# A change to a kernel

A Trainium2 kernel in raw Bass. Each change is traced through the code before it is run; then its result is given, and at the end why.

## The inputs

From the reference program:

~~~python
kernel_name = 'mk_perceiver_d1_seqx_r4_1ae3d5'
~~~

The reference program's inputs, by name, type and shape:

~~~text
x: float32 [2, 64, 256]
ctx_1024: float32 [2, 1024, 256]
L0_xattn_Wq: float32 [256, 1024]
L0_xattn_Wkv: float32 [256, 2048]
L0_xattn_null_key: float32 [64]
L0_xattn_null_value: float32 [64]
L0_xattn_Wout: float32 [1024, 256]
L0_xattn_bout: float32 [256]
L0_attn_Wq: float32 [256, 256]
L0_attn_Wk: float32 [256, 256]
L0_attn_Wv: float32 [256, 512]
L0_attn_Wg: float32 [256, 512]
L0_attn_Wgk1: float32 [256, 16]
L0_attn_Wgk2: float32 [16, 256]
L0_attn_bgk2: float32 [256]
L0_attn_Wo: float32 [512, 256]
L0_attn_g_norm_weight: float32 [128]
L0_ffn_wg: float32 [256, 8]
L0_ffn_fc1_w: float32 [8, 1024, 256]
L0_ffn_fc1_b: float32 [8, 1024]
L0_ffn_fc2_w: float32 [8, 1024, 256]
L0_ffn_fc2_b: float32 [8, 256]
L0_ffn_ln_gamma: float32 [256]
L0_ffn_ln_beta: float32 [256]
~~~

## The kernel

This version passes the check below. Parts that the changes do not touch are left out, as marked.

~~~python
from contextlib import ExitStack
import numpy as np
import concourse.bass as bass
from concourse import mybir
F32 = mybir.dt.float32
F32R = mybir.dt.float32r
BF16 = mybir.dt.bfloat16
F16 = mybir.dt.float16
U32 = mybir.dt.uint32
ALU = mybir.AluOpType
ACT = mybir.ActivationFunctionType
AX = mybir.AxisListType
P = 128
B, S, D = 2, 64, 256
NK = 1024
H, DH = 16, 64
INNER = H * DH
DC = D // P
CK = 256
NC = NK // CK
KT = CK // P
G = 2
HG = H // G
PG = HG // 2
NPAIR = H // 2
PK = PG // KT
LH, LDK, LDV, LR = 4, 64, 128, 16
UNIT = 1024.0
SCORE_SCALE = DH ** -0.5 / UNIT ** 2
LEVELS = [32, 16, 8, 4, 2, 1]
NL = len(LEVELS)
GATE_NORM = 16.0
E, FH = 8, 1024
FC = FH // P
N_TOK = B * S
CAP = 2 * int(1.25 * ((N_TOK + E - 1) // E))
SLOTS = 64
LN_EPS = 1e-5
GATE_EPS = 1.1920929e-07
assert B * S == P and CAP <= SLOTS
C_EYE, C_ONES, C_STRICT, C_IOTA8, C_FIRST, C_MASK, C_DECAY, C_SLOT = 0, 128, 256, 384, 392, 400, 784, 1552
C_WIDTH = C_SLOT + E * SLOTS
def shape_constants():
    c = np.zeros((P, C_WIDTH), np.float32)
    t = np.arange(P)
    c[:, C_EYE:C_EYE + P] = np.eye(P)
    c[:, C_STRICT:C_STRICT + P] = t[:, None] < t[None, :]
    c[:, C_ONES:C_ONES + P] = 1.0
    c[:, C_IOTA8:C_IOTA8 + E] = np.arange(E)
    c[:, C_FIRST:C_FIRST + E] = np.arange(E) * SLOTS + 1
    for n, half in enumerate(LEVELS):
        block, right = t // (2 * half), t // half % 2 == 1
        edge = block * 2 * half + half
        cols = t[right]
        same = block[:, None] == block[None, cols]
        c[:, C_MASK + n * 64:C_MASK + (n + 1) * 64] = same & ~right[:, None]
        u, at = t[:, None], t[None, :]
        in_right = (u >= edge[None, :]) & (u <= at)
        in_left = (u > at) & (u < edge[None, :])
        c[:, C_DECAY + n * P:C_DECAY + (n + 1) * P] = np.where(right[None, :], in_right, in_left)
    c[:, C_SLOT:] = np.arange(1, E * SLOTS + 1)
    return c
def block_kernel(nc, a, out):
    with ExitStack() as whole:
        def sem(name):
            return whole.enter_context(nc.semaphore(name))
        def alloc(stack, name, shape, dt=F32):
            return stack.enter_context(nc.sbuf_tensor(name, shape, dt))
        ps = whole.enter_context(nc.psum_tensor("ps", [P, 8, 512], F32))
        def keep(name, shape, dt=F32):
            return alloc(whole, name, shape, dt)
        const = keep("const", [P, C_WIDTH])
        eye = const[:, C_EYE:C_EYE + P]
        strict = const[:, C_STRICT:C_STRICT + P]
        ones = const[:, C_ONES:C_ONES + P]
        iota8 = const[:, C_IOTA8:C_IOTA8 + E]
        first_slot = const[:, C_FIRST:C_FIRST + E]
        slot_no = const[:, C_SLOT:C_SLOT + E * SLOTS]
        minus_half = keep("minus_half", [P, LH])
        warmer = keep("warmer", [P, 512], BF16)
        strict_b = keep("strict_b", [P, P], BF16)
        ones_b = keep("ones_b", [P, P], BF16)
        x0 = keep("x0", [P, D])
        x1 = keep("x1", [P, D])
        x2 = keep("x2", [P, D])
        xn = keep("xn", [P, D])
        xnT = keep("xnT", [P, DC, P])
# ... lines 88 to 91 left out
        stat = keep("stat", [P, 4, 16])
        w_lq = keep("w_lq", [P, DC, LH * LDK])
        w_lk = keep("w_lk", [P, DC, LH * LDK])
        w_lv = keep("w_lv", [P, DC, LH * LDV])
        w_lg = keep("w_lg", [P, DC, LH * LDV])
# ... lines 97 to 102 left out
        attn_a = ExitStack()
# ... lines 104 to 113 left out
        NE = 4
# ... lines 115 to 118 left out
        null_k = alloc(attn_a, "null_k", [P, P])
        null_kt = alloc(attn_a, "null_kt", [P, P])
        qT = alloc(attn_a, "qT", [P, NPAIR, P])
        alloc(attn_a, "rest_of_seven_experts", [P, 5888])
        attn_b = ExitStack()
        w_v = alloc(attn_b, "w_v", [P, DC, INNER])
        w_out = alloc(attn_b, "w_out", [P, FC, D])
# ... lines 126 to 138 left out
        lin = ExitStack()
        lqT = alloc(lin, "lqT", [P, 2, 2, P])
        lkT = alloc(lin, "lkT", [P, 2, P])
        lowT = alloc(lin, "lowT", [32, P])
        gate = alloc(lin, "gate", [P, 4, LH * LDK])
        lv = alloc(lin, "lv", [P, LH * LDV])
        silu = alloc(lin, "silu", [P, 2, LH * LDV])
        decay_p1 = alloc(lin, "decay_p1", [P, 4, P])
        decay_rest = alloc(lin, "decay_rest", [P, 2, NL - 4, P])
        kx = alloc(lin, "kx", [P, 2, NL, P])
        qx = alloc(lin, "qx", [P, 2, NL, 2, P])
        att = alloc(lin, "att", [P, LH, P])
        lo = qx[:].rearrange("p j n r t -> p (j n r t)").rearrange("p (k d) -> p k d", d=LH * LDV)
        loT = decay_p1
        lstat = alloc(lin, "lstat", [P, 4, LH])
        lin.close()
        moe = whole
        top = alloc(moe, "top", [P, E])
# ... lines 157 to 178 left out
        ld_x = sem("ld_x")
        ld_eye = sem("ld_eye")
        ld_const = sem("ld_const")
        null_sums = sem("null_sums")
        null_values = sem("null_values")
        half_ready = sem("half_ready")
        warmer_ready = sem("warmer_ready")
# ... lines 186 to 199 left out
        rstd_ready = sem("rstd_ready")
        xn_ready = sem("xn_ready")
        xnT_psum = sem("xnT_psum")
# ... lines 203 to 242 left out
        qk_ready = sem("qk_ready")
        v_psum = sem("v_psum")
        v_ready = sem("v_ready")
        g_psum = sem("g_psum")
        gln_ready = sem("gln_ready")
        g_ready = sem("g_ready")
        dec_psum = sem("dec_psum")
        dec_ready = sem("dec_ready")
        dec_copy = sem("dec_copy")
        lk_ready = sem("lk_ready")
        gtanh_ready = sem("gtanh_ready")
        kx_ready = sem("kx_ready")
        kx_pool = sem("kx_pool")
        gain_ready = sem("gain_ready")
        own_psum = sem("own_psum")
        qx_ready = sem("qx_ready")
        lev_psum = sem("lev_psum")
        att_ready = sem("att_ready")
        lo_psum = sem("lo_psum")
        sq_ready = sem("sq_ready")
        ms_ready = sem("ms_ready")
        lr_ready = sem("lr_ready")
        lo_ready = sem("lo_ready")
# ... lines 266 to 293 left out
        NU = len(units)
        STEPS = NU * KT
        AHEAD = KT + 1
        def mix_bank(half, g):
            return 2 * half + g
        K_BANK, S_BANK = 4, 6
        NULL_BANK = (3, 0)
        Y_BANK = (2, 5)
        def den_bank(g):
            return (4, 6)[g]
        def value_bank(g):
            return (5, 7)[g]
        def w_k_piece(w, i):
            return w[:, i // KT, :, (i % KT) * PK * P:(i % KT + 1) * PK * P]
        block = whole.enter_context(nc.Block())
        @block.sync
        def _(sp):
            def load_ctxT(n):
                if n >= 2:
                    if n == 2:
                        sp.wait_ge(first_ready, 1)
                    else:
                        sp.wait_ge(ctxT_ready, n - 2)
                cols = slice(n * CK, (n + 1) * CK)
                sp.dma_start(stage_t[:, n % 2], a["ctxT"][:, cols].rearrange("(c p) n -> p c n", p=P)).then_inc(ld_ctxT[n], 16)
            def load_ctx(n):
                if n >= 2:
                    sp.wait_ge(ctx_ready, n - 1)
                rows = slice(n * CK, (n + 1) * CK)
                sp.dma_start(stage_n[:, n % 2], a["ctx"][rows].rearrange("(t p) d -> p t d", p=P)).then_inc(ld_ctx[n], 16)
            def load_wk(i):
                sp.dma_start(w_k_piece(w_k_stage, i),
                             a["Wkv"][:, i * PK * P:(i + 1) * PK * P].rearrange("(c p) n -> p c n", p=P)).then_inc(ld_wk[i], 16)
            def chunked(name, p=P):
                return a[name].rearrange("(c p) n -> p c n", p=p)
            def in_each_row(name):
                return a[name].rearrange("(o d) -> o d", o=1).broadcast_to([P, a[name].shape[0]])
            sp.dma_start(x0[:], a["x"]).then_inc(ld_x, 16)
            sp.dma_start(const[:, 0:C_STRICT], a["const"][:, 0:C_STRICT]).then_inc(ld_eye, 16)
            load_wk(0)
            load_ctxT(0)
            for half in range(2):
                cols = slice(half * 512, (half + 1) * 512)
                sp.dma_start(w_q[:, :, cols], chunked("Wq")[:, :, cols]).then_inc(ld_wq[half], 16)
            load_wk(1)
            sp.dma_start(null_k[:], a["null_k"]).then_inc(ld_null, 16)
# ... lines 340 to 343 left out
            load_ctxT(1)
            load_ctx(1)
            sp.dma_start(const[:, C_STRICT:], a["const"][:, C_STRICT:]).then_inc(ld_const, 16)
            sp.dma_start(bout[:], in_each_row("bout")).then_inc(ld_small, 16)
            sp.dma_start(gamma[:], in_each_row("gamma")).then_inc(ld_small, 16)
            sp.dma_start(beta[:], in_each_row("beta")).then_inc(ld_small, 16)
            sp.dma_start(gnorm[:], in_each_row("gnorm")).then_inc(ld_small, 16)
            sp.dma_start(b1[:], a["b1"]).then_inc(ld_small, 16)
            def spread_queries(g):
                sp.wait_ge(q_low, g + 1)
                for r in range(2):
                    for half in range(2):
                        sp.dma_start(q_two[64 * half:64 * half + 64, g, r],
                                     q_split[64 * r:64 * r + 64, g]).then_inc(ld_q[g], 16)
            spread_queries(0)
            spread_queries(1)
            for e in range(E):
                half = SLOTS * (e % 2)
                sp.dma_start(b2[half:half + SLOTS, e // 2, :],
                             a["b2"][e:e + 1, :].broadcast_to([SLOTS, D])).then_inc(ld_small, 16)
            sp.dma_start(w_v[:], a["Wkv"][:, INNER:2 * INNER].rearrange("(c p) n -> p c n", p=P)).then_inc(ld_wv, 16)
            sp.dma_start(w_out[:], chunked("Wout")).then_inc(ld_wv, 16)
# ... lines 366 to 378 left out
            for e in range(E):
# ... lines 380 to 384 left out
                if e == 2:
                    sp.wait_ge(mix_done, STEPS)
                    sp.wait_ge(esum_ready, STEPS)
                if e == 7:
                    sp.wait_ge(wo_psum, 1)
                sp.dma_start(w1[e][:], a["fc1T"][e].rearrange("(c p) n -> p c n", p=P)).then_inc(ld_exp[e], 16)
                sp.dma_start(w2[e][:], a["fc2"][e].rearrange("(c p) n -> p c n", p=P)).then_inc(ld_exp[e], 16)
# ... lines 392 to 395 left out
        def _(pool):
            nc.gpsimd.memset(warmer[:], 0.5).then_inc(warmer_ready, 1)
            nc.gpsimd.memset(minus_half[:], -0.5).then_inc(half_ready, 1)
            pool.wait_ge(half_ready, 1)
            def low_part(dst, full, high):
                return nc.gpsimd.tensor_tensor(dst, full, high.bitcast(F32), ALU.subtract)
            def low_wk(i):
                pool.wait_ge(wk_high, i + 1)
                low_part(w_k_piece(w_k_l, i), w_k_piece(w_k_stage, i), w_k_piece(w_k_h, i)).then_inc(wk_ready[i], 1)
            def low_ctxT(n):
                pool.wait_ge(ctxT_high, n)
                low_part(ctxT_l[:, n % 2], stage_t[:, n % 2], ctxT_h[:, n % 2]).then_inc(ctxT_ready, 1)
            def low_ctx(n):
                pool.wait_ge(ctx_high, n + 1)
                low_part(ctx_l[:, n % 2], stage_n[:, n % 2], ctx_h[:, n % 2]).then_inc(ctx_ready, 1)
            for n in range(3):
                pool.wait_ge(var_ready, n + 1)
                nc.gpsimd.tensor_tensor(stat[:, n, 9:10], stat[:, n, 8:9], minus_half[:, 0:1], ALU.pow).then_inc(rstd_ready, 1)
                if n == 0:
# ... lines 415 to 421 left out
                    for r in range(2):
                        row = slice(64 * r, 64 * r + 1)
                        heads = ex_sum[row].rearrange("p (j r) b q -> p r j (b q)", r=2)[:, r]
                        nc.gpsimd.tensor_copy(heads, null_ex[row]).then_inc(null_sums, 1)
                    pool.wait_ge(null_sums, 2)
                    low_ctx(0)
                    for n in range(1, B * NC):
                        low_ctx(n)
                        if n + 1 < B * NC:
                            low_ctxT(n + 1)
                    pool.wait_ge(ld_null_v, 16)
                    nc.gpsimd.tensor_scalar(null_ex[:], null_ex[:], null_v[:], None, ALU.mult).then_inc(null_values, 1)
                    pool.wait_ge(ld_const, 16)
                    nc.gpsimd.tensor_copy(strict_b[:], strict).then_inc(triangle_ready, 1)
                    nc.gpsimd.tensor_copy(ones_b[:], ones).then_inc(triangle_ready, 1)
                    pool.wait_ge(wo_psum, 1)
                    nc.gpsimd.memset(lowT[:], 1.0).then_inc(zero_ready, 1)
                    nc.gpsimd.memset(lqT[:], 0.0).then_inc(zero_ready, 1)
                if n == 1:
                    pool.wait_ge(lk_ready, 1)
                    for pair, first, last in ((1, 0, 4), (0, 4, NL), (1, 4, NL)):
                        pool.wait_ge(dec_copy, 1 if first == 0 else 2)
                        dec = decay_p1[:] if first == 0 else decay_rest[:, pair]
                        nc.gpsimd.tensor_tensor(kx[:, pair, first:last], dec,
                                                lkT[:, pair].unsqueeze(1).broadcast_to([P, last - first, P]),
                                                ALU.mult).then_inc(kx_pool, 1)
                    pool.wait_ge(ms_ready, 1)
                    nc.gpsimd.tensor_tensor(lstat[:, 2], lstat[:, 1], minus_half[:], ALU.pow).then_inc(lr_ready, 1)
                if n == 2:
                    nc.gpsimd.memset(hT[:], 0.0).then_inc(zero_ready, 1)
            pool.wait_ge(var_ready, 4)
            nc.gpsimd.tensor_tensor(stat[:, 3, 9:10], stat[:, 3, 8:9], minus_half[:, 0:1], ALU.pow).then_inc(rstd_ready, 1)
        @block.scalar
        def _(act):
            seq = [0]
            def link(ins):
                seq[0] += 1
                ins.then_inc(act_seq, 1)
                act.wait_ge(act_seq, seq[0])
            def copy(dst, src, done):
                nc.scalar.activation(dst, src, ACT.Copy).then_inc(done, 1)
            def split_wk(i):
                act.wait_ge(ld_wk[i], 16)
                copy(w_k_piece(w_k_h, i), w_k_piece(w_k_stage, i), wk_high)
# ... lines 466 to 516 left out
            link(nc.scalar.activation(gate[:, 1], gate[:, 0], ACT.Exp, scale=-1.0))
            nc.scalar.activation(gate[:, 2], gate[:, 1], ACT.Ln, bias=1.0).then_inc(gln_ready, 1)
            act.wait_ge(qk_psum, 1)
            copy(lkT[:], ps[:, 5, 0:2 * P].rearrange("p (j t) -> p j t", j=2), lk_ready)
            def decay_exp(dst, bank, done):
                nc.scalar.activation(dst, ps[:, bank], ACT.Exp, scale=1.0 / GATE_NORM).then_inc(done, 1)
            act.wait_ge(dec_psum, 1)
            decay_exp(ps[:, 6], 6, dec_ready)
            act.wait_ge(dec_psum, 2)
            decay_exp(decay_p1[:].rearrange("p l t -> p (l t)"), 7, dec_copy)
            decay_exp(ps[:, 7], 7, dec_ready)
            act.wait_ge(dec_psum, 3)
            decay_exp(decay_rest[:].rearrange("p j l t -> p (j l t)"), 2, dec_copy)
            decay_exp(ps[:, 2], 2, dec_ready)
            act.preload_act_table_set("exp_and_others")
            act.wait_ge(v_psum, 1)
            copy(lv[:], ps[:, 4], v_ready)
            act.wait_ge(g_psum, 1)
            nc.scalar.activation(silu[:, 0], ps[:, 5], ACT.Tanh, scale=0.5).then_inc(gtanh_ready, 1)
            for h in range(LH):
                act.wait_ge(lo_psum, h // 2 + 1)
                nc.scalar.activation(lo[:, 0, h * LDV:(h + 1) * LDV],
                                     ps[:, 2 + h // 2, (h % 2) * LDV:(h % 2 + 1) * LDV], ACT.Square,
                                     accum_out=lstat[:, 0, h:h + 1]).then_inc(sq_ready, 1)
            for half in range(2):
                act.wait_ge(loT_psum, half + 1)
                copy(loT[:, 2 * half:2 * half + 2], ps[:, 6 + half, 0:2 * P].rearrange("p (c t) -> p c t", t=P), loT_ready)
            act.wait_ge(xnT_psum, 3)
            copy(xnT[:], ps[:, 0, 0:DC * P].rearrange("p (c t) -> p c t", c=DC), xnT_ready)
            act.wait_ge(below_ready, 1)
# ... lines 547 to 568 left out
        def _(dve):
            V = nc.vector
            seq = [0]
            def link(ins):
                seq[0] += 1
                ins.then_inc(dve_seq, 1)
                dve.wait_ge(dve_seq, seq[0])
            def norm_stats(n, src):
                link(V.bn_stats(stat[:, n, 0:6], src))
                link(V.bn_aggr(stat[:, n, 6:8], stat[:, n, 0:6]))
                V.tensor_scalar(stat[:, n, 8:9], stat[:, n, 7:8], LN_EPS, None, ALU.add).then_inc(var_ready, 1)
            def normalise(n, dst, src):
                dve.wait_ge(rstd_ready, n + 1)
                return V.tensor_scalar(dst, src, stat[:, n, 6:7], stat[:, n, 9:10], ALU.subtract, ALU.mult)
            def low_part(dst, full, high):
                return V.tensor_tensor(dst, full, high.bitcast(F32), ALU.subtract)
            def split_wk(i):
                dve.wait_ge(wk_high, i + 1)
                low_part(w_k_piece(w_k_l, i), w_k_piece(w_k_stage, i), w_k_piece(w_k_h, i)).then_inc(wk_ready[i], 1)
            def high_ctxT(n):
                dve.wait_ge(ld_ctxT[n], 16)
                if n >= 2:
                    dve.wait_ge(k_psum, G * KT * (n - 1))
                V.tensor_copy(ctxT_h[:, n % 2], stage_t[:, n % 2]).then_inc(ctxT_high, 1)
            def high_ctx(n):
                dve.wait_ge(ld_ctx[n], 16)
                if n >= 2:
                    dve.wait_ge(mix_done, G * KT * (n - 1))
                V.tensor_copy(ctx_h[:, n % 2], stage_n[:, n % 2]).then_inc(ctx_high, 1)
            def split_queries(g):
                dve.wait_ge(q_tanh, g + 1)
                full = qT[:, PG * g:PG * (g + 1)]
                V.tensor_scalar(q_split[:, g, 0], full, UNIT, None, ALU.mult).then_inc(q_high, 1)
                dve.wait_ge(q_high, g + 1)
                V.scalar_tensor_tensor(out=q_split[:, g, 1], in0=full, scalar=UNIT, in1=q_split[:, g, 0], op0=ALU.mult,
                                       op1=ALU.subtract).then_inc(q_low, 1)
            def low_keys(kp):
                u, i = divmod(kp, KT)
                for r in range(2):
                    mine, other = slice(64 * r, 64 * r + 64), slice(64 - 64 * r, 128 - 64 * r)
                    dve.wait_ge(k_high, 2 * kp + r + 1)
                    V.scalar_tensor_tensor(out=keys[other, u % 2, PK * i:PK * (i + 1), r],
                                           in0=ps[mine, K_BANK + kp % 2].rearrange("p (j n) -> p j n", j=PK), scalar=UNIT,
                                           in1=keys[mine, u % 2, PK * i:PK * (i + 1), r], op0=ALU.mult,
                                           op1=ALU.subtract).then_inc(k_ready, 1)
            def evacuate(u):
                b, c, g = units[u]
                dve.wait_ge(mix_done, KT * (u + 1))
                for half in range(DC):
                    V.tensor_copy(mixT[:, half, HG * g:HG * (g + 1), b, :],
                                  ps[:, mix_bank(half, g)].rearrange("p (h q) -> p h q", q=S)).then_inc(mixT_ready, 1)
            def add_to_sum(s):
                b, c, g = units[s // KT]
                total = ex_sum[:, HG * g:HG * (g + 1), b, :]
                if s == 0:
                    dve.wait_ge(null_sums, 2)
                else:
                    dve.wait_ge(esum_ready, s)
                V.tensor_tensor(total, total, ps[:, S_BANK + s % 2].rearrange("p (h q) -> p h q", q=S),
                                ALU.add).then_inc(esum_ready, 1)
# ... lines 629 to 672 left out
            for g in range(G):
# ... lines 674 to 677 left out
                dve.wait_ge(share_ready, g + 1)
                V.tensor_tensor(mine, mine, share[:, g], ALU.mult).then_inc(o_ready, 1)
            dve.wait_ge(wo_psum, 1)
            norm_stats(1, ps[:, 2, 0:D])
            normalise(1, xn[:], ps[:, 2, 0:D]).then_inc(xn_ready, 1)
            V.tensor_copy(x1[:], ps[:, 2, 0:D]).then_inc(x1_ready, 1)
            dve.wait_ge(low_psum, 1)
            dve.wait_ge(zero_ready, 3)
            V.tensor_copy(lowT[0:LR], ps[0:LR, 3, 0:P]).then_inc(low_ready, 1)
            queries = ps[:, 1, 0:2 * P].rearrange("p (j t) -> p j t", j=2)
            def scaled_queries(r):
                rows = slice(64 * r, 64 * r + 64)
                V.tensor_scalar(lqT[rows, :, r, :], queries[rows], LDK ** -0.5, None, ALU.mult).then_inc(qk_ready, 1)
            dve.wait_ge(gln_ready, 1)
            V.scalar_tensor_tensor(out=gate[:, 3], in0=ps[:, 3, D:2 * D], scalar=0.0, in1=gate[:, 2], op0=ALU.min,
                                   op1=ALU.subtract).then_inc(g_ready, 1)
            dve.wait_ge(qk_psum, 1)
            scaled_queries(0)
            scaled_queries(1)
            dve.wait_ge(qk_ready, 2)
            dve.wait_ge(lk_ready, 1)
            def decayed_queries(pair, first, dec):
                count = dec.shape[1]
                V.tensor_tensor(qx[:, pair, first:first + count], dec.unsqueeze(2).broadcast_to([P, count, 2, P]),
                                lqT[:, pair].unsqueeze(1).broadcast_to([P, count, 2, P]), ALU.mult).then_inc(qx_ready, 1)
            def in_bank(bank):
                return ps[:, bank].rearrange("p (l t) -> p l t", t=P)
            dve.wait_ge(dec_ready, 1)
            V.tensor_tensor(kx[:, 0, 0:4], in_bank(6), lkT[:, 0].unsqueeze(1).broadcast_to([P, 4, P]),
                            ALU.mult).then_inc(kx_ready, 1)
            decayed_queries(0, 0, in_bank(6))
            dve.wait_ge(dec_ready, 2)
            decayed_queries(1, 0, in_bank(7))
            dve.wait_ge(dec_ready, 3)
            decayed_queries(0, 4, in_bank(2)[:, 0:2])
            decayed_queries(1, 4, in_bank(2)[:, 2:4])
            dve.wait_ge(own_psum, 1)
            V.tensor_tensor(att[:], ps[:, 0].rearrange("p (h t) -> p h t", t=P), eye.unsqueeze(1).broadcast_to([P, LH, P]),
                            ALU.mult).then_inc(att_ready, 1)
            for n, half in enumerate(LEVELS):
                dve.wait_ge(lev_psum, 1 + n // 2)
                at = 256 * (n % 2)
                src = ps[:, (1, 6, 7)[n // 2], at:at + 256].rearrange("p (h m l) -> p h m l", h=LH, l=half)
                mask = const[:, C_MASK + 64 * n:C_MASK + 64 * n + 64].bitcast(U32).rearrange("p (m l) -> p m l", l=half)
                mask = mask.unsqueeze(1).broadcast_to([P, LH, 64 // half, half])
                dst = att[:].rearrange("p h (m w l) -> p h m w l", w=2, l=half)[:, :, :, 1, :]
                dve.wait_ge(att_ready, n + 1)
                V.copy_predicated(dst, mask, src).then_inc(att_ready, 1)
            dve.wait_ge(gtanh_ready, 1)
            link(V.scalar_tensor_tensor(out=silu[:, 1], in0=silu[:, 0], scalar=1.0, in1=ps[:, 5], op0=ALU.add,
                                        op1=ALU.mult))
            V.tensor_tensor(lo[:, 1].rearrange("p (h d) -> p h d", d=LDV),
                            silu[:, 1].rearrange("p (h d) -> p h d", d=LDV),
                            gnorm[:].unsqueeze(1).broadcast_to([P, LH, LDV]), ALU.mult).then_inc(gain_ready, 1)
            dve.wait_ge(sq_ready, 4)
            V.tensor_scalar(lstat[:, 1], lstat[:, 0], 4.0 / LDV, 4.0 * LN_EPS, ALU.mult, ALU.add).then_inc(ms_ready, 1)
            dve.wait_ge(lr_ready, 1)
            dve.wait_ge(gain_ready, 1)
            for h in range(LH):
                V.scalar_tensor_tensor(out=lo[:, 2, h * LDV:(h + 1) * LDV],
                                       in0=ps[:, 2 + h // 2, (h % 2) * LDV:(h % 2 + 1) * LDV],
                                       scalar=lstat[:, 2, h:h + 1], in1=lo[:, 1, h * LDV:(h + 1) * LDV],
                                       op0=ALU.mult, op1=ALU.mult).then_inc(lo_ready, 1)
            dve.wait_ge(lw_psum, 1)
            norm_stats(2, ps[:, 4, 0:D])
            normalise(2, xn[:], ps[:, 4, 0:D]).then_inc(xn_ready, 1)
            V.tensor_tensor(x2[:], ps[:, 4, 0:D], beta[:], ALU.add).then_inc(x2_ready, 1)
            dve.wait_ge(xn_ready, 3)
            link(V.tensor_copy(xn_h[:], xn[:]))
            low_part(xn_l[:], xn[:], xn_h[:]).then_inc(xn_split, 1)
            dve.wait_ge(rl_psum, 1)
            logits = ps[:, 1, 0:E]
            link(V.max(top[:], logits))
            link(V.max_index(top_idx[:], top[:], logits))
            V.tensor_tensor(pick[:], iota8.unsqueeze(1).broadcast_to([P, 2, E]),
                            top_idx[:, 0:2].unsqueeze(2).broadcast_to([P, 2, E]), ALU.is_equal).then_inc(pick_ready, 1)
            V.tensor_scalar(below[:], top[:], top[:, 0:1], None, ALU.subtract).then_inc(below_ready, 1)
            dve.wait_ge(loc_psum, 1)
            places = ps[:, 2, 0:2 * E].rearrange("p (k e) -> p k e", k=2)
# ... lines 757 to 764 left out
            def one_hot(cols):
                link(V.tensor_scalar(onehot[:, cols], slot_no[:, cols], slot[:, 0:1], None, ALU.is_equal))
                V.scalar_tensor_tensor(out=onehot[:, cols], in0=slot_no[:, cols], scalar=slot[:, 1:2],
                                       in1=onehot[:, cols].bitcast(F32), op0=ALU.is_equal, op1=ALU.add).then_inc(oh_ready, 1)
# ... lines 769 to 778 left out
            def gated_one_hot():
                for k in range(2):
                    ins = V.tensor_scalar(gated[:, k], slot_no, slot[:, k:k + 1], gates[:, k:k + 1], ALU.is_equal,
                                          ALU.mult)
                link(ins)
                V.tensor_tensor(gated[:, 0], gated[:, 0], gated[:, 1], ALU.add).then_inc(gated_ready, 1)
# ... lines 785 to 802 left out
            def rows_out(n):
                dve.wait_ge(y_psum, n + 1)
                if n >= 2:
                    dve.wait_ge(c_psum, n - 1)
                V.scalar_tensor_tensor(out=ysb[:, n % 2], in0=ps[:, Y_BANK[n % 2], 0:D], scalar=0.5, in1=b2[:, n],
                                       op0=ALU.mult, op1=ALU.add).then_inc(y_ready, 1)
# ... lines 809 to 826 left out
        def _(pe):
            MM = nc.tensor.matmul
            def warm(n, bank):
                for _ in range(n):
                    MM(ps[:, bank], warmer[:, 0:P], warmer[:], start=True, stop=True)
            def transpose_xn(n):
                pe.wait_ge(xn_ready, n + 1)
                for c in range(DC):
                    last = nc.tensor.transpose(ps[:, 0, c * P:(c + 1) * P], xn[:, c * P:(c + 1) * P], eye)
                last.then_inc(xnT_psum, 1)
            def split_product(dst, lhs, rhs, start, stop):
                parts = [(0, 0), (0, 1), (1, 0)]
                for m, (i, j) in enumerate(parts):
                    last = MM(dst, lhs[i], rhs[j], start=start and m == 0, stop=stop and m == len(parts) - 1)
                return last
# ... lines 842 to 889 left out
            def denominators(g):
                pe.wait_ge(esum_ready, STEPS - (G - 1 - g) * KT)
                for j in range(PG):
                    for r in range(2):
                        h = HG * g + 2 * j + r
                        last = MM(ps[64 * r:64 * r + 64, den_bank(g), j * P:(j + 1) * P], ones[:, 0:DH],
                                  ex_sum[:, h].rearrange("p b q -> p (b q)"), start=True, stop=True)
                last.then_inc(den_psum, 1)
# ... lines 898 to 910 left out
            def output(g):
                if g == 0:
                    pe.wait_ge(x0_ready, 1)
                    pe.wait_ge(mixT_last, DC)
                    MM(ps[:, 2, 0:D], eye, x0[:], start=True, stop=False)
                pe.wait_ge(o_ready, g + 1)
                for n in range(4 * g, 4 * g + 4):
                    last = MM(ps[:, 2, 0:D], mixedT[:, n], w_out[:, n], start=False, stop=n == FC - 1)
                if g == G - 1:
                    last.then_inc(wo_psum, 1)
# ... lines 921 to 942 left out
            LAG = 2
# ... lines 944 to 960 left out
            output(0)
            output(1)
            warm(10, 7)
            transpose_xn(1)
            warm(2, 7)
            pe.wait_ge(xnT_ready, 2)
            pe.wait_ge(ld_lin, 16 * 8)
# ... lines 968 to 971 left out
            def query_or_key(w, weight, j):
                for c in range(DC):
                    last = MM(ps[:, (1, 5)[w], j * P:(j + 1) * P], weight[:, c, j * P:(j + 1) * P],
                              xnT[:, c], start=c == 0, stop=c == DC - 1)
                return last
            query_or_key(0, w_lq, 0)
            pe.wait_ge(low_ready, 1)
            MM(ps[:, 3, D:2 * D], lowT[0:LR + 1], w_gk2[0:LR + 1], start=True, stop=True).then_inc(logit_psum, 1)
            query_or_key(0, w_lq, 1)
            query_or_key(1, w_lk, 0)
            query_or_key(1, w_lk, 1).then_inc(qk_psum, 1)
            pe.wait_ge(g_ready, 1)
            for pair in range(2):
                MM(ps[:, 6 + pair], gate[:, 3, pair * P:(pair + 1) * P], const[:, C_DECAY:C_DECAY + 4 * P], start=True,
                   stop=True).then_inc(dec_psum, 1)
            for pair in range(2):
                last = MM(ps[:, 2, 2 * pair * P:2 * (pair + 1) * P], gate[:, 3, pair * P:(pair + 1) * P],
                          const[:, C_DECAY + 4 * P:C_DECAY + NL * P], start=True, stop=True)
            last.then_inc(dec_psum, 1)
            pe.wait_ge(qk_ready, 2)
            pe.wait_ge(lk_ready, 1)
            for pair in range(2):
                last = MM(ps[:, 0, 2 * pair * P:2 * (pair + 1) * P], lkT[:, pair], lqT[:, pair], start=True, stop=True)
            last.then_inc(own_psum, 1)
            def level(pair, n):
                half, at = LEVELS[n], 256 * (n % 2) + 128 * pair
                right = qx[:, pair, n].rearrange("p r (m w l) -> p r m w l", w=2, l=half)[:, :, :, 1, :]
                return MM(ps[:, (1, 6, 7)[n // 2], at:at + 128], kx[:, pair, n], right, start=True, stop=True)
            pe.wait_ge(kx_ready, 1)
            pe.wait_ge(qx_ready, 1)
            for n in range(4):
                level(0, n)
            MM(ps[:, 4], xnT[:, 0], w_lv[:, 0], start=True, stop=False)
            MM(ps[:, 4], xnT[:, 1], w_lv[:, 1], start=False, stop=True).then_inc(v_psum, 1)
            pe.wait_ge(kx_pool, 1)
            pe.wait_ge(qx_ready, 2)
            for n in range(4):
                last = level(1, n)
                if n % 2:
                    last.then_inc(lev_psum, 1)
            MM(ps[:, 5], xnT[:, 0], w_lg[:, 0], start=True, stop=False)
            for pair in range(2):
                pe.wait_ge(kx_pool, 2 + pair)
                pe.wait_ge(qx_ready, 3 + pair)
                for n in range(4, NL):
                    last = level(pair, n)
            last.then_inc(lev_psum, 1)
            MM(ps[:, 5], xnT[:, 1], w_lg[:, 1], start=False, stop=True).then_inc(g_psum, 1)
            pe.wait_ge(v_ready, 1)
            for h in range(LH):
                pe.wait_ge(att_ready, NL + 1)
                last = MM(ps[:, 2 + h // 2, (h % 2) * LDV:(h % 2 + 1) * LDV], att[:, h], lv[:, h * LDV:(h + 1) * LDV],
                          start=True, stop=True)
                if h % 2:
                    last.then_inc(lo_psum, 1)
            pe.wait_ge(x1_ready, 1)
            MM(ps[:, 4, 0:D], eye, x1[:], start=True, stop=False)
            warm(6, 0)
            for h in range(LH):
                pe.wait_ge(lo_ready, h + 1)
                last = nc.tensor.transpose(ps[:, 6 + h // 2, (h % 2) * P:(h % 2 + 1) * P], lo[:, 2, h * P:(h + 1) * P], eye)
                if h % 2:
                    last.then_inc(loT_psum, 1)
            for h in range(LH):
# ... lines 1036 to 1054 left out
            def dispatch(dst, c, cols):
                MM(dst, xn_h[:, c * P:(c + 1) * P], onehot[:, cols], start=True, stop=False)
                return MM(dst, xn_l[:, c * P:(c + 1) * P], onehot[:, cols], start=False, stop=True)
# ... lines 1058 to 1064 left out
            def up(n):
                for j in range(2):
                    pe.wait_ge(ld_exp[2 * n + j], 32)
                for half in range(2):
                    if n:
                        pe.wait_ge(hid_ready, 2 * (n - 1) + half + 1)
                    for c in range(DC):
                        for j in range(2):
                            e = 2 * n + j
                            last = MM(ps[SLOTS * j:SLOTS * (j + 1), half], xd[:, c, e * SLOTS:(e + 1) * SLOTS],
                                      w1[e][:, c, half * 512:(half + 1) * 512], start=c == 0, stop=c == DC - 1)
                    last.then_inc(f1_psum, 1)
            def turn(n):
                for half in range(2):
                    pe.wait_ge(hid_ready, 2 * n + half + 1)
                    if n:
                        pe.wait_ge(hu_ready, 2 * (n - 1) + half + 1)
                    for c in range(4):
                        last = nc.tensor.transpose(ps[:, 6 + half, c * P:(c + 1) * P],
                                                   hid[:, (4 * half + c) * P:(4 * half + c + 1) * P], eye)
                    last.then_inc(hidT_psum, 1)
            def down(n):
                pe.wait_ge(hT_ready, 2 * n + 2)
                if n >= 2:
                    pe.wait_ge(y_ready, n - 1)
                for c in range(FC):
                    for j in range(2):
                        last = MM(ps[SLOTS * j:SLOTS * (j + 1), Y_BANK[n % 2], 0:D], hT[:, n % 2, c, j], w2[2 * n + j][:, c],
                                  start=c == 0, stop=c == FC - 1)
                last.then_inc(y_psum, 1)
            def combine(n):
                pe.wait_ge(y_ready, n + 1)
                if n == 0:
                    pe.wait_ge(gatedT_ready, 1)
                MM(ps[:, 4, 0:D], gatedT[:, n], ysb[:, n % 2], start=False, stop=n == E // 2 - 1).then_inc(c_psum, 1)
# ... lines 1100 to 1123 left out
_PLAIN = {
# ... lines 1125 to 1129 left out
def kernel(**inputs):
# ... lines 1131 to 1133 left out
    arrays = {short: v[name] for short, name in _PLAIN.items()}
# ... lines 1135 to 1141 left out
    for r in range(2):
        null_k[DH * r:DH * (r + 1), DH * r:DH * (r + 1)] = v["L0_xattn_null_key"][:, None]
    arrays["null_k"], arrays["null_v"] = null_k, np.tile(v["L0_xattn_null_value"], 2)[:, None]
    arrays["const"] = shape_constants()
    nc = _bacc.Bacc("TRN2", target_bir_lowering=False, num_devices=1)
    feed, a = {}, {}
    for name, x in arrays.items():
        feed[f"in_{name}"] = x = np.ascontiguousarray(x)
        a[name] = nc.dram_tensor(f"in_{name}", x.shape, mybir.dt.from_np(x.dtype), kind="ExternalInput").ap()
    out = nc.dram_tensor("out_x", (P, D), F32, kind="ExternalOutput").ap()
# ... lines 1152 to 1155 left out
~~~

## The check

Each version is built for the chip and then run in the instruction-level simulator with its race detector on. The run must end, and the outputs must be finite and agree with the reference within bounds. A version can fail by a data race, a semaphore race, a deadlock, NaN or inf, wrong values, a read of memory that it has not written, or a refusal by the build. The simulator fills memory that was never written with NaN and refuses most reads of bytes that still belong to an earlier tile.

## Change 1, to the kernel above

~~~diff
--- before.py
+++ after.py
@@ -38,10 +38,12 @@
 LN_EPS = 1e-5
 GATE_EPS = 1.1920929e-07
 assert B * S == P and CAP <= SLOTS
-C_EYE, C_ONES, C_STRICT, C_IOTA8, C_FIRST, C_MASK, C_DECAY, C_SLOT = 0, 128, 256, 384, 392, 400, 784, 1552
-C_WIDTH = C_SLOT + E * SLOTS
+C_EYE, C_ONES, C_STRICT, C_IOTA8, C_FIRST, C_MASK, C_SLOT = 0, 128, 256, 384, 392, 400, 784
+C_HEAD = C_SLOT + E * SLOTS
+C_WIDTH = C_HEAD + 2
 def shape_constants():
     c = np.zeros((P, C_WIDTH), np.float32)
+    reach = np.zeros((P, NL * P), np.float32)
     t = np.arange(P)
     c[:, C_EYE:C_EYE + P] = np.eye(P)
     c[:, C_STRICT:C_STRICT + P] = t[:, None] < t[None, :]
@@ -57,9 +59,11 @@
         u, at = t[:, None], t[None, :]
         in_right = (u >= edge[None, :]) & (u <= at)
         in_left = (u > at) & (u < edge[None, :])
-        c[:, C_DECAY + n * P:C_DECAY + (n + 1) * P] = np.where(right[None, :], in_right, in_left)
-    c[:, C_SLOT:] = np.arange(1, E * SLOTS + 1)
-    return c
+        reach[:, n * P:(n + 1) * P] = np.where(right[None, :], in_right, in_left)
+    c[:, C_SLOT:C_HEAD] = np.arange(1, E * SLOTS + 1)
+    for r in range(2):
+        c[64 * r:64 * r + 64, C_HEAD + r] = 1.0
+    return c, reach
 def block_kernel(nc, a, out):
     with ExitStack() as whole:
         def sem(name):
@@ -76,10 +80,12 @@
         iota8 = const[:, C_IOTA8:C_IOTA8 + E]
         first_slot = const[:, C_FIRST:C_FIRST + E]
         slot_no = const[:, C_SLOT:C_SLOT + E * SLOTS]
+        head_ones = const[:, C_HEAD:C_HEAD + 2]
         minus_half = keep("minus_half", [P, LH])
         warmer = keep("warmer", [P, 512], BF16)
         strict_b = keep("strict_b", [P, P], BF16)
         ones_b = keep("ones_b", [P, P], BF16)
+        decay_mask = keep("decay_mask", [P, NL * P], F32R)
         x0 = keep("x0", [P, D])
         x1 = keep("x1", [P, D])
         x2 = keep("x2", [P, D])
@@ -119,7 +125,8 @@
         null_k = alloc(attn_a, "null_k", [P, P])
         null_kt = alloc(attn_a, "null_kt", [P, P])
         qT = alloc(attn_a, "qT", [P, NPAIR, P])
-        alloc(attn_a, "rest_of_seven_experts", [P, 5888])
+        mask_stage = alloc(attn_a, "mask_stage", [P, NL * P])
+        alloc(attn_a, "rest_of_seven_experts", [P, 5120])
         attn_b = ExitStack()
         w_v = alloc(attn_b, "w_v", [P, DC, INNER])
         w_out = alloc(attn_b, "w_out", [P, FC, D])
@@ -141,8 +148,12 @@
         lkT = alloc(lin, "lkT", [P, 2, P])
         lowT = alloc(lin, "lowT", [32, P])
         gate = alloc(lin, "gate", [P, 4, LH * LDK])
+        gate_h = alloc(lin, "gate_h", [P, LH * LDK], F32R)
+        gate_l = alloc(lin, "gate_l", [P, LH * LDK], F32R)
+        own_scale = alloc(lin, "own_scale", [P, LH])
         lv = alloc(lin, "lv", [P, LH * LDV])
         silu = alloc(lin, "silu", [P, 2, LH * LDV])
+        own = silu[:, 1, 0:2 * P].rearrange("p (j t) -> p j t", j=2)
         decay_p1 = alloc(lin, "decay_p1", [P, 4, P])
         decay_rest = alloc(lin, "decay_rest", [P, 2, NL - 4, P])
         kx = alloc(lin, "kx", [P, 2, NL, P])
@@ -150,6 +161,8 @@
         att = alloc(lin, "att", [P, LH, P])
         lo = qx[:].rearrange("p j n r t -> p (j n r t)").rearrange("p (k d) -> p k d", d=LH * LDV)
         loT = decay_p1
+        turn_o = kx[:, 0, 0:LH]
+        turn_x = att[:, 0]
         lstat = alloc(lin, "lstat", [P, 4, LH])
         lin.close()
         moe = whole
@@ -179,6 +192,7 @@
         ld_x = sem("ld_x")
         ld_eye = sem("ld_eye")
         ld_const = sem("ld_const")
+        ld_reach = sem("ld_reach")
         null_sums = sem("null_sums")
         null_values = sem("null_values")
         half_ready = sem("half_ready")
@@ -255,6 +269,15 @@
         kx_pool = sem("kx_pool")
         gain_ready = sem("gain_ready")
         own_psum = sem("own_psum")
+        own_ready = sem("own_ready")
+        own_scaled = sem("own_scaled")
+        own_written = sem("own_written")
+        coarse_ready = sem("coarse_ready")
+        g_high = sem("g_high")
+        g_low = sem("g_low")
+        mask_ready = sem("mask_ready")
+        turn_ready = sem("turn_ready")
+        lo_turn = sem("lo_turn")
         qx_ready = sem("qx_ready")
         lev_psum = sem("lev_psum")
         att_ready = sem("att_ready")
@@ -344,6 +367,7 @@
             load_ctxT(1)
             load_ctx(1)
             sp.dma_start(const[:, C_STRICT:], a["const"][:, C_STRICT:]).then_inc(ld_const, 16)
+            sp.dma_start(mask_stage[:], a["reach"]).then_inc(ld_reach, 16)
             sp.dma_start(bout[:], in_each_row("bout")).then_inc(ld_small, 16)
             sp.dma_start(gamma[:], in_each_row("gamma")).then_inc(ld_small, 16)
             sp.dma_start(beta[:], in_each_row("beta")).then_inc(ld_small, 16)
@@ -385,6 +409,7 @@
                 if e == 2:
                     sp.wait_ge(mix_done, STEPS)
                     sp.wait_ge(esum_ready, STEPS)
+                    sp.wait_ge(mask_ready, 1)
                 if e == 7:
                     sp.wait_ge(wo_psum, 1)
                 sp.dma_start(w1[e][:], a["fc1T"][e].rearrange("(c p) n -> p c n", p=P)).then_inc(ld_exp[e], 16)
@@ -434,11 +459,18 @@
                     pool.wait_ge(ld_const, 16)
                     nc.gpsimd.tensor_copy(strict_b[:], strict).then_inc(triangle_ready, 1)
                     nc.gpsimd.tensor_copy(ones_b[:], ones).then_inc(triangle_ready, 1)
+                    pool.wait_ge(ld_reach, 16)
+                    nc.gpsimd.tensor_copy(decay_mask[:], mask_stage[:]).then_inc(mask_ready, 1)
                     pool.wait_ge(wo_psum, 1)
                     nc.gpsimd.memset(lowT[:], 1.0).then_inc(zero_ready, 1)
                     nc.gpsimd.memset(lqT[:], 0.0).then_inc(zero_ready, 1)
                 if n == 1:
                     pool.wait_ge(lk_ready, 1)
+                    for r in range(2):
+                        rows = slice(64 * r, 64 * r + 64)
+                        pool.wait_ge(qk_ready, r + 1)
+                        nc.gpsimd.tensor_tensor(own[rows], lqT[rows, :, r, :], lkT[rows], ALU.mult).then_inc(own_ready, 1)
+                        pool.wait_ge(own_ready, r + 1)
                     for pair, first, last in ((1, 0, 4), (0, 4, NL), (1, 4, NL)):
                         pool.wait_ge(dec_copy, 1 if first == 0 else 2)
                         dec = decay_p1[:] if first == 0 else decay_rest[:, pair]
@@ -528,9 +560,22 @@
             act.wait_ge(dec_psum, 3)
             decay_exp(decay_rest[:].rearrange("p j l t -> p (j l t)"), 2, dec_copy)
             decay_exp(ps[:, 2], 2, dec_ready)
+            act.wait_ge(own_psum, 1)
+            copy(own_scale[:], ps[:, 0, 0:LH], own_scaled)
+            act.wait_ge(own_scaled, 1)
+            for h in range(LH):
+                nc.scalar.activation(att[:, h], eye, ACT.Copy, scale=own_scale[:, h:h + 1]).then_inc(own_written, 1)
             act.preload_act_table_set("exp_and_others")
             act.wait_ge(v_psum, 1)
             copy(lv[:], ps[:, 4], v_ready)
+            act.wait_ge(lev_psum, 1)
+            act.wait_ge(own_written, LH)
+            for n in range(2):
+                half = LEVELS[n]
+                for left in range(0, P, 2 * half):
+                    rows, right = slice(left, left + half), slice(left + half, left + 2 * half)
+                    src = ps[rows, 1, 256 * n:256 * n + 256].rearrange("p (h t) -> p h t", h=LH)
+                    copy(att[rows, :, right], src[:, :, left // 2:left // 2 + half], coarse_ready)
             act.wait_ge(g_psum, 1)
             nc.scalar.activation(silu[:, 0], ps[:, 5], ACT.Tanh, scale=0.5).then_inc(gtanh_ready, 1)
             for h in range(LH):
@@ -679,7 +724,9 @@
                 V.tensor_tensor(mine, mine, share[:, g], ALU.mult).then_inc(o_ready, 1)
             dve.wait_ge(wo_psum, 1)
             norm_stats(1, ps[:, 2, 0:D])
-            normalise(1, xn[:], ps[:, 2, 0:D]).then_inc(xn_ready, 1)
+            V.tensor_scalar(xn[:], ps[:, 2, 0:D], stat[:, 1, 6:7], None, ALU.subtract).then_inc(xn_ready, 1)
+            dve.wait_ge(rstd_ready, 2)
+            V.tensor_scalar(turn_x, eye, stat[:, 1, 9:10], None, ALU.mult).then_inc(turn_ready, 1)
             V.tensor_copy(x1[:], ps[:, 2, 0:D]).then_inc(x1_ready, 1)
             dve.wait_ge(low_psum, 1)
             dve.wait_ge(zero_ready, 3)
@@ -689,8 +736,12 @@
                 rows = slice(64 * r, 64 * r + 64)
                 V.tensor_scalar(lqT[rows, :, r, :], queries[rows], LDK ** -0.5, None, ALU.mult).then_inc(qk_ready, 1)
             dve.wait_ge(gln_ready, 1)
-            V.scalar_tensor_tensor(out=gate[:, 3], in0=ps[:, 3, D:2 * D], scalar=0.0, in1=gate[:, 2], op0=ALU.min,
-                                   op1=ALU.subtract).then_inc(g_ready, 1)
+            for dst, done in ((gate_h, g_high), (gate[:, 3], g_ready)):
+                V.scalar_tensor_tensor(out=dst[:], in0=ps[:, 3, D:2 * D], scalar=0.0, in1=gate[:, 2], op0=ALU.min,
+                                       op1=ALU.subtract).then_inc(done, 1)
+            dve.wait_ge(g_high, 1)
+            dve.wait_ge(g_ready, 1)
+            low_part(gate_l[:], gate[:, 3], gate_h[:]).then_inc(g_low, 1)
             dve.wait_ge(qk_psum, 1)
             scaled_queries(0)
             scaled_queries(1)
@@ -711,17 +762,17 @@
             dve.wait_ge(dec_ready, 3)
             decayed_queries(0, 4, in_bank(2)[:, 0:2])
             decayed_queries(1, 4, in_bank(2)[:, 2:4])
-            dve.wait_ge(own_psum, 1)
-            V.tensor_tensor(att[:], ps[:, 0].rearrange("p (h t) -> p h t", t=P), eye.unsqueeze(1).broadcast_to([P, LH, P]),
-                            ALU.mult).then_inc(att_ready, 1)
-            for n, half in enumerate(LEVELS):
+            dve.wait_ge(own_written, LH)
+            for n in range(2, NL):
+                half = LEVELS[n]
                 dve.wait_ge(lev_psum, 1 + n // 2)
                 at = 256 * (n % 2)
                 src = ps[:, (1, 6, 7)[n // 2], at:at + 256].rearrange("p (h m l) -> p h m l", h=LH, l=half)
                 mask = const[:, C_MASK + 64 * n:C_MASK + 64 * n + 64].bitcast(U32).rearrange("p (m l) -> p m l", l=half)
                 mask = mask.unsqueeze(1).broadcast_to([P, LH, 64 // half, half])
                 dst = att[:].rearrange("p h (m w l) -> p h m w l", w=2, l=half)[:, :, :, 1, :]
-                dve.wait_ge(att_ready, n + 1)
+                if n > 2:
+                    dve.wait_ge(att_ready, n - 2)
                 V.copy_predicated(dst, mask, src).then_inc(att_ready, 1)
             dve.wait_ge(gtanh_ready, 1)
             link(V.scalar_tensor_tensor(out=silu[:, 1], in0=silu[:, 0], scalar=1.0, in1=ps[:, 5], op0=ALU.add,
@@ -729,15 +780,16 @@
             V.tensor_tensor(lo[:, 1].rearrange("p (h d) -> p h d", d=LDV),
                             silu[:, 1].rearrange("p (h d) -> p h d", d=LDV),
                             gnorm[:].unsqueeze(1).broadcast_to([P, LH, LDV]), ALU.mult).then_inc(gain_ready, 1)
-            dve.wait_ge(sq_ready, 4)
+            dve.wait_ge(gain_ready, 1)
+            for half in range(2):
+                cols = slice(2 * half * LDV, 2 * (half + 1) * LDV)
+                dve.wait_ge(lo_psum, half + 1)
+                dve.wait_ge(sq_ready, 2 * (half + 1))
+                V.tensor_tensor(lo[:, 2, cols], ps[:, 2 + half, 0:2 * LDV], lo[:, 1, cols], ALU.mult).then_inc(lo_ready, 1)
             V.tensor_scalar(lstat[:, 1], lstat[:, 0], 4.0 / LDV, 4.0 * LN_EPS, ALU.mult, ALU.add).then_inc(ms_ready, 1)
             dve.wait_ge(lr_ready, 1)
-            dve.wait_ge(gain_ready, 1)
             for h in range(LH):
-                V.scalar_tensor_tensor(out=lo[:, 2, h * LDV:(h + 1) * LDV],
-                                       in0=ps[:, 2 + h // 2, (h % 2) * LDV:(h % 2 + 1) * LDV],
-                                       scalar=lstat[:, 2, h:h + 1], in1=lo[:, 1, h * LDV:(h + 1) * LDV],
-                                       op0=ALU.mult, op1=ALU.mult).then_inc(lo_ready, 1)
+                V.tensor_scalar(turn_o[:, h], eye, lstat[:, 2, h:h + 1], None, ALU.mult).then_inc(lo_turn, 1)
             dve.wait_ge(lw_psum, 1)
             norm_stats(2, ps[:, 4, 0:D])
             normalise(2, xn[:], ps[:, 4, 0:D]).then_inc(xn_ready, 1)
@@ -961,7 +1013,11 @@
             output(0)
             output(1)
             warm(10, 7)
-            transpose_xn(1)
+            pe.wait_ge(xn_ready, 2)
+            pe.wait_ge(turn_ready, 1)
+            for c in range(DC):
+                last = MM(ps[:, 0, c * P:(c + 1) * P], xn[:, c * P:(c + 1) * P], turn_x, start=True, stop=True)
+            last.then_inc(xnT_psum, 1)
             warm(2, 7)
             pe.wait_ge(xnT_ready, 2)
             pe.wait_ge(ld_lin, 16 * 8)
@@ -980,18 +1036,26 @@
             query_or_key(0, w_lq, 1)
             query_or_key(1, w_lk, 0)
             query_or_key(1, w_lk, 1).then_inc(qk_psum, 1)
-            pe.wait_ge(g_ready, 1)
+            def decay_part(part, pair, dst, cols, start, stop):
+                return MM(dst, part[:, pair * P:(pair + 1) * P], decay_mask[:, cols], start=start, stop=stop,
+                          skip_group_check=True)
+            near, far = slice(0, 4 * P), slice(4 * P, NL * P)
+            pe.wait_ge(mask_ready, 1)
+            pe.wait_ge(g_high, 1)
             for pair in range(2):
-                MM(ps[:, 6 + pair], gate[:, 3, pair * P:(pair + 1) * P], const[:, C_DECAY:C_DECAY + 4 * P], start=True,
-                   stop=True).then_inc(dec_psum, 1)
+                decay_part(gate_h, pair, ps[:, 6 + pair], near, True, False)
+            pe.wait_ge(g_low, 1)
             for pair in range(2):
-                last = MM(ps[:, 2, 2 * pair * P:2 * (pair + 1) * P], gate[:, 3, pair * P:(pair + 1) * P],
-                          const[:, C_DECAY + 4 * P:C_DECAY + NL * P], start=True, stop=True)
+                decay_part(gate_l, pair, ps[:, 6 + pair], near, False, True).then_inc(dec_psum, 1)
+            for part in (gate_h, gate_l):
+                for pair in range(2):
+                    last = decay_part(part, pair, ps[:, 2, 2 * pair * P:2 * (pair + 1) * P], far,
+                                      part is gate_h and pair == 0, part is gate_l)
             last.then_inc(dec_psum, 1)
-            pe.wait_ge(qk_ready, 2)
-            pe.wait_ge(lk_ready, 1)
+            MM(ps[:, 4], xnT[:, 0], w_lv[:, 0], start=True, stop=False)
+            pe.wait_ge(own_ready, 2)
             for pair in range(2):
-                last = MM(ps[:, 0, 2 * pair * P:2 * (pair + 1) * P], lkT[:, pair], lqT[:, pair], start=True, stop=True)
+                last = MM(ps[:, 0, 2 * pair:2 * pair + 2], own[:, pair], head_ones, start=True, stop=True)
             last.then_inc(own_psum, 1)
             def level(pair, n):
                 half, at = LEVELS[n], 256 * (n % 2) + 128 * pair
@@ -1001,7 +1065,6 @@
             pe.wait_ge(qx_ready, 1)
             for n in range(4):
                 level(0, n)
-            MM(ps[:, 4], xnT[:, 0], w_lv[:, 0], start=True, stop=False)
             MM(ps[:, 4], xnT[:, 1], w_lv[:, 1], start=False, stop=True).then_inc(v_psum, 1)
             pe.wait_ge(kx_pool, 1)
             pe.wait_ge(qx_ready, 2)
@@ -1009,17 +1072,19 @@
                 last = level(1, n)
                 if n % 2:
                     last.then_inc(lev_psum, 1)
-            MM(ps[:, 5], xnT[:, 0], w_lg[:, 0], start=True, stop=False)
             for pair in range(2):
                 pe.wait_ge(kx_pool, 2 + pair)
                 pe.wait_ge(qx_ready, 3 + pair)
                 for n in range(4, NL):
                     last = level(pair, n)
             last.then_inc(lev_psum, 1)
-            MM(ps[:, 5], xnT[:, 1], w_lg[:, 1], start=False, stop=True).then_inc(g_psum, 1)
+            for c in range(DC):
+                last = MM(ps[:, 5], xnT[:, c], w_lg[:, c], start=c == 0, stop=c == DC - 1)
+            last.then_inc(g_psum, 1)
             pe.wait_ge(v_ready, 1)
+            pe.wait_ge(coarse_ready, 6)
             for h in range(LH):
-                pe.wait_ge(att_ready, NL + 1)
+                pe.wait_ge(att_ready, NL - 2)
                 last = MM(ps[:, 2 + h // 2, (h % 2) * LDV:(h % 2 + 1) * LDV], att[:, h], lv[:, h * LDV:(h + 1) * LDV],
                           start=True, stop=True)
                 if h % 2:
@@ -1028,8 +1093,10 @@
             MM(ps[:, 4, 0:D], eye, x1[:], start=True, stop=False)
             warm(6, 0)
             for h in range(LH):
-                pe.wait_ge(lo_ready, h + 1)
-                last = nc.tensor.transpose(ps[:, 6 + h // 2, (h % 2) * P:(h % 2 + 1) * P], lo[:, 2, h * P:(h + 1) * P], eye)
+                pe.wait_ge(lo_ready, h // 2 + 1)
+                pe.wait_ge(lo_turn, h + 1)
+                last = MM(ps[:, 6 + h // 2, (h % 2) * P:(h % 2 + 1) * P], lo[:, 2, h * P:(h + 1) * P], turn_o[:, h],
+                          start=True, stop=True)
                 if h % 2:
                     last.then_inc(loT_psum, 1)
             for h in range(LH):
@@ -1142,7 +1209,7 @@
     for r in range(2):
         null_k[DH * r:DH * (r + 1), DH * r:DH * (r + 1)] = v["L0_xattn_null_key"][:, None]
     arrays["null_k"], arrays["null_v"] = null_k, np.tile(v["L0_xattn_null_value"], 2)[:, None]
-    arrays["const"] = shape_constants()
+    arrays["const"], arrays["reach"] = shape_constants()
     nc = _bacc.Bacc("TRN2", target_bir_lowering=False, num_devices=1)
     feed, a = {}, {}
     for name, x in arrays.items():
~~~

### Trace

1. The diff, hunk by hunk.
   - Constants: the decay columns leave `const`. `C_SLOT` becomes 784, `C_HEAD` 1296, `C_WIDTH` 1298. `reach` [128, 768] is new.
   - SBUF: `decay_mask` F32R, `mask_stage` carved from the filler (768 + 5120 = 5888), `gate_h`, `gate_l`, `own_scale`. Aliases: `own` on `silu[:, 1]`, `turn_o` on `kx[:, 0, 0:4]`, `turn_x` on `att[:, 0]`.
   - Semaphores: `ld_reach`, `own_*`, `coarse_ready`, `g_high`, `g_low`, `mask_ready`, `turn_ready`, `lo_turn`.
   - SP: a `reach` load, and a `mask_ready` wait at e == 2.
   - Pool: mask copy and `own` products.
   - ACT: `own_scale`, four `att[:, h]` writes, six coarse copies from bank 1.
   - DVE: norm 1 split in two, gate split, levels 0 and 1 dropped, `lo` product before the rms, `turn_o`.
   - PE: diagonal matmuls in banks 0, 6 and 7; split decay in banks 6, 7 and 2; own sums in bank 0; bank 4 and 5 products moved; new waits.
   - Host: `arrays["reach"]`.

2. Constants. Masks end at 400 + 6·64 = 784, where the slots start. Slots end at 784 + 512 = 1296, and `head_ones` is 1296:1298. The second const DMA covers 256:1298. Does PE read `head_ones` before it lands? Pool executes `pool.wait_ge(ld_const, 16)` before the mask copy, and PE has `pe.wait_ge(mask_ready, 1)` before the own sums. Ordered.

3. Space. `const` shrinks by 766·4 = 3064 bytes, `decay_mask` adds 3072, and `attn_a` is unchanged. `lin` grows by 1024 + 1024 + 16 bytes, and its base is in left-out lines, so no total can be formed.

4. `mask_stage`. SP loads it, Pool waits `ld_reach` 16 and copies to F32R (values 0 and 1). Expert 2 and later wait `mask_ready` 1 before overwriting that region. The lines for experts 0 and 1 are partly left out; the filler region sits at the end of `attn_a`. Does the new wait form a cycle? Pool's copy needs context work and null values, none of which needs expert 2 in printed lines. No cycle appears.

5. Norm 1. `xn` = x − mean, and `turn_x` = eye·rstd after `rstd_ready` 2. Pool produces that from `var_ready` 2, incremented by `norm_stats(1, ...)`. The matmul gives out[d, t] = xn[t, d]·rstd[t], the old normalised transpose. PE waits `xn_ready` 2 and `turn_ready` 1. ACT's later write to `att[:, 0]` follows `own_psum`, which PE issues after the reading matmuls; matmuls complete in order.

6. Gate split. The loop writes `gate_h` (F32R) and `gate[:, 3]`, then waits on both, then forms `gate_l`. Pair 0 and pair 1 of `gate_h` open banks 6 and 7 with start=True, and `gate_l` adds and increments `dec_psum` to 1 and 2.
   In bank 2, is pair 1's `gate_h` product, with start False, adding onto stale data? Pair 0's start clears the written bits of the whole 2 KiB bank (the Trainium skill, PSUM — Partial Sum Buffer), so pair 1 on columns 256:512 overwrites; both `gate_l` products then add. `dec_psum` reaches 3. The sums are right.

7. Own terms. Pool waits `lk_ready`, then `qk_ready` 1 and 2, and writes rows 0:64 and 64:128 of `own`. PE waits `own_ready` 2. For pair 1, r = 1, column 3 of bank 0 is head 3's diagonal. ACT copies [128, 4] to `own_scale`, waits `own_scaled`, then writes diag(own) per head. `own` shares bytes with `silu[:, 1]`, which DVE writes only after `gtanh_ready`, itself behind `g_psum`, later than `own_psum` on PE. That reuse is ordered. Bank 0's earlier content was copied before `xnT_ready` 2.

8. Moved PE products. Bank 4 opens with `xnT[:, 0]` and closes after pair 0's levels 0 to 3, with nothing else in that bank between. Bank 5 needs the key copy finished: Pool waits `lk_ready` before `own_ready`, and PE waits `own_ready` 2. Bank 1 levels follow `own_ready` 2, hence `qk_ready` 2, so the queries have been read.

9. Coarse copies. Level 0: half 32, left 0 and 64. Level 1: half 16, left 0, 32, 64 and 96. That is six copies, matching `coarse_ready` 6. For left = 64 at level 0, source columns are 32:64 of each head's 64 and destination columns are 96:128, the second block. Start partitions are all multiples of 32. `lev_psum` 1 comes after both pairs of levels 0 and 1. Values are right.

10. Who else writes `att` then? DVE waits `dve.wait_ge(own_written, LH)` and, for n = 2, `lev_psum` 2. Its destination is
    `att[:].rearrange("p h (m w l) -> p h m w l", w=2, l=half)[:, :, :, 1, :]`:
    all 128 partitions, columns 8:16, 24:32, 40:48, 56:64 and so on, all heads. ACT's first copy writes partitions 0:32, columns 32:64, all heads. The two patterns share partitions 0:32, columns 40:48 and 56:64.
    Is there an order? ACT waits only `lev_psum` 1 and `own_written` 4 before these copies. DVE waits `lev_psum` 2, `own_written` and its own `att_ready`. `coarse_ready` is waited on by PE alone, and ACT never waits for `att_ready`. PE's level 2 and 3 products do not depend on ACT's copies, so `lev_psum` 2 carries no order from them. No chain exists in either direction.

11. Does the predicate remove the overlap? At n = 2 the mask is zero at row 0, column 40 (different 16-wide blocks), so the value stored there should be ACT's. But the operand's pattern names those bytes, and the mask is data. As a pair of accesses by pattern, these are two unordered writes to the same SBUF bytes; the Trainium skill does not say that a predicated write claims only its selected elements. The same holds at n = 3, 4 and 5, and for level 1's copies (rows 0:16, columns 16:32, against 24:32 at n = 2). In the old code DVE did all levels itself, chained by `att_ready`.

12. Level counts. DVE has n = 2..5, so `att_ready` ends at 4 = NL − 2, which PE waits for. The waits for n = 3, 4, 5 are 1, 2, 3. Consistent.

13. Output part. DVE reads bank 2 only after `sq_ready` 2 and bank 3 after `sq_ready` 4, so ACT's Square is off that bank. `lo_ready` reaches 2 and PE waits h // 2 + 1. `lstat[:, 1]` follows `sq_ready` 4; `turn_o` overwrites `kx` after all level products, through `g_psum`. out[d, t] = lo[t, d]·scale[t] in banks 6 and 7, whose level data DVE has already consumed. No fault.

14. Weighing. Deadlock, counts, PSUM bits and values hold in the printed lines. What stays open is step 10: ACT's coarse copies and DVE's predicated copies write overlapping patterns of `att` with no semaphore between them. That holds on every schedule for a detector that goes by access pattern; only one that follows the mask would let it through. The forecast is a data race on `att`, first at the n = 2 `copy_predicated`.

Verdict before the run: it fails with a data race (chance of passing: 30 in 100).

### Result

The version failed with a data race.

~~~text
RaceCondition: Single-core race (core 0)
WRITE(att) without proper synchronization with prior op WRITE(att) which is Activation instruction #191, but this WRITE is only synchronized with Activation instructions through #189.
Prior Instruction I-602 : ACT Activation wait:S[own_written]>=4 out=[dt.float32@att_set+32:[[512, 32], [128, 4], [1, 32]]] in=[dt.float32@ps_set+512:[[4096, 32], [64, 4], [1, 32]], 0, 1, 0] func=ActivationFunctionType.Copy  update:S[coarse_ready]++1
Current Instruction I-1085 : DVE CopyPredicated wait:S[lev_psum]>=2 out=[dt.float32@att_set+8:[[512, 128], [16, 32], [1, 8]]] in=[dt.uint32@const_set+528:[[1298, 128], [0, 4], [1, 64]], dt.float32@ps_set+3072:[[4096, 128], [1, 256]]]  update:S[att_ready]++1
~~~

## Trying a fix

Step 10 found this. Activation #191, I-602, is the first coarse copy (offset 32, 32 partitions); I-1085 is the n = 2 `copy_predicated` (offset 8). DVE is synchronized only through #189. DVE must wait for `coarse_ready` 6 before its loop; that orders all six copies ahead of all four levels.

~~~diff
--- before.py
+++ after.py
@@ -764,4 +764,5 @@
             decayed_queries(1, 4, in_bank(2)[:, 2:4])
             dve.wait_ge(own_written, LH)
+            dve.wait_ge(coarse_ready, 6)
             for n in range(2, NL):
                 half = LEVELS[n]
~~~

The loop runs 2 + 4 = 6 copies, each incrementing `coarse_ready`, so the wait covers them all. No cycle shows: the copies need `v_psum`, `lev_psum` 1 and `own_written` 4, whose DVE inputs precede the wait. PE's later products need no `att_ready` before `g_psum`. The masked writes keep the copied values. No space changes. The remaining risk is a second race among the aliases, or a precision fault in the split decay, that the first error hid. Chance of passing: 85 in 100.

The patched version passed the check.

The run confirms that one wait removes the reported race and that no further fault shows in the check; the patched version was not run on a chip. The patch cures the fault: every coarse copy now comes before the first predicated write. It gives up the overlap of those copies with DVE's levels. It also makes `dve.wait_ge(own_written, LH)` redundant, and PE's `coarse_ready` wait too, which `att_ready` 4 implies.

## Why change 1 failed

The deciding rule comes from the message: the race detector counts a predicated copy as a write of its whole output pattern, whatever the mask selects. Before the change DVE wrote every level itself, chained by `att_ready`, so no second engine wrote these bytes. The change gave levels 0 and 1 to ACT and left DVE without a wait on `coarse_ready`.

Chip: unclear. The n = 2 mask is zero on the shared elements, and nothing shown settles whether unselected elements are rewritten. If they are, an ACT block could be undone (not run).

The trace in hindsight. Step 10 decided it, and its shared columns and partitions recount correctly. Step 11 rested on a guess about the checker, that the pattern and not the mask counts; the message settles that doubt for the checker, not for the chip. Step 3 could form no total because the base of `lin` is left out, and step 4 depended on left-out lines for experts 0 and 1. The patched version keeps the carving and loads of both steps, and the level counts of step 12, and it passed.

To carry over. When part of a tile's writes moves to a second engine, check that, wherever the two engines' output patterns overlap, a chain of waits orders one engine's write before the other's, in either direction. For this check, compare whole output patterns of `copy_predicated` and not only the elements its mask selects.
